# A change to a kernel

A Trainium2 kernel in Tile. Each change is traced through the code before it is run; then its result is given, and at the end why.

## The inputs

The reference program's inputs, by name, type and shape:

~~~text
L0_attn_x: float32 [4, 512, 128]
L0_attn_W_in: float32 [256, 128]
L0_attn_conv_w: float32 [128, 1, 5]
L0_attn_conv_b: float32 [128]
L0_attn_a_param: float32 [128]
L0_attn_W_out: float32 [128, 128]
L0_attn_ln_w: float32 [128]
L0_attn_ln_b: float32 [128]
L0_ffn_router_W: float32 [128, 8]
L0_ffn_router_b: float32 [8]
L0_ffn_W1: float32 [8, 128, 512]
L0_ffn_b1: float32 [8, 512]
L0_ffn_W2: float32 [8, 512, 128]
L0_ffn_b2: float32 [8, 128]
L1_attn_Wq: float32 [128, 1024]
L1_attn_Wk: float32 [128, 512]
L1_attn_Wv: float32 [128, 512]
L1_attn_Wo: float32 [1024, 128]
L1_ffn_Wqkv: float32 [6, 128, 3072]
L1_ffn_q_scale: float32 [6, 64]
L1_ffn_k_scale: float32 [6, 64]
L1_ffn_Wo: float32 [6, 1024, 128]
L1_ffn_ln_g: float32 [6, 128]
L1_ffn_ln_b: float32 [6, 128]
L1_ffn_W1: float32 [6, 128, 682]
L1_ffn_b1: float32 [6, 682]
L1_ffn_W2: float32 [6, 341, 128]
L1_ffn_b2: float32 [6, 128]
~~~

## The kernel

This version passes the check below. Parts that the changes do not touch are left out, as marked.

~~~python
from contextlib import ExitStack
import concourse.bass as bass
import concourse.tile as tile
from concourse import mybir
from concourse._compat import with_exitstack
from concourse.masks import make_identity
F32 = mybir.dt.float32
BF16 = mybir.dt.bfloat16
AF = mybir.ActivationFunctionType
ALU = mybir.AluOpType
AX = mybir.AxisListType
PSUM = bass.MemoryType.PSUM
P = 128
B, T, D = 4, 512, 128
NC = T // P
EPS = 1e-5
MASKED = -(2.0**100)
NE, DFF = 8, 512
NFC = DFF // P
NH, NKV = 8, 4
GSCALE = 128.0**-0.5
DEPTH, HEADS, DH, WIN = 6, 16, 64, 32
INNER = HEADS * DH
DI = 341
DI_CH = ((0, 128), (128, 128), (256, 85))
QB = 64
KB = WIN + QB
SW = WIN + P
QK_SCALE = 8.0
V_CONVW, V_CONVB, V_A, V_EB1 = 0, 5, 6, 7
V_LNG = V_EB1 + NE * NFC
V_LNB = V_LNG + DEPTH
V_B2 = V_LNB + DEPTH
V_B1 = V_B2 + DEPTH
NV = V_B1 + DEPTH * 6
R_LNW, R_LNB, R_RB = 0, 128, 256
R_QS = R_RB + NE
R_KS = R_QS + DEPTH * DH
NR = R_KS + DEPTH * DH
C_COS, C_SIN = 0, 512
C_ROT = 1024
C_DESC = C_ROT + 4 * NC * DH
NCONST = C_DESC + NE
M_BAND = 4 * KB
NM = 2 * M_BAND + T
@with_exitstack
def fused(ctx: ExitStack, tc: tile.TileContext, a: dict, out: bass.AP):
    nc = tc.nc
    cp = ctx.enter_context(tc.tile_pool(name="const", bufs=1))
    sm = ctx.enter_context(tc.tile_pool(name="small", bufs=4))
    xp = ctx.enter_context(tc.tile_pool(name="resid", bufs=1))
    pp = ctx.enter_context(tc.tile_pool(name="psum", bufs=2, space=PSUM))
    def psum(tag, name):
        return pp.tile([P, 2, 512] if tag == "S" else [P, 512], F32, tag=tag, name=name)
    turn = [0]
    def evac(o, i):
        turn[0] += 1
        if turn[0] % 3:
            nc.scalar.copy(o, i)
        else:
            nc.vector.tensor_copy(o, i)
    def chunks(x):
        return x.rearrange("p (c d) -> p c d", c=NC)
    vec = cp.tile([P, NV], F32, name="vec")
    row = cp.tile([P, NR], F32, name="row")
    cst = cp.tile([P, NCONST], F32, name="cst")
    ident = cp.tile([P, P], F32, name="ident")
    make_identity(nc, ident)
    ident_h = cp.tile([P, P], BF16, name="ident_h")
    nc.vector.tensor_copy(ident_h, ident)
    neg_half = cp.tile([P, 1], F32, name="neg_half")
    nc.vector.memset(neg_half, -0.5)
    mask_h = cp.tile([P, NM], BF16, name="mask_h")
    bands = [mask_h[:, i * M_BAND : (i + 1) * M_BAND] for i in range(2)]
    causal = mask_h[:, 2 * M_BAND :]
    def vcol(n, rows=P, base=0):
        return vec[base : base + rows, n : n + 1]
    xA = [xp.tile([P, NC, D], F32, name=f"xA{b}") for b in range(B)]
    def layernorm(o, i, tag):
        st = sm.tile([P, NC, 6], F32, tag="ln_st", name=f"st_{tag}")
        mv = sm.tile([P, NC, 2], F32, tag="ln_mv", name=f"mv_{tag}")
        rs = sm.tile([P, NC], F32, tag="ln_rs", name=f"rs_{tag}")
        for c in range(NC):
            nc.vector.bn_stats(st[:, c, :], i[:, c, :])
            nc.vector.bn_aggr(mv[:, c, :], st[:, c, :])
        nc.vector.tensor_scalar(rs, mv[:, :, 1], EPS, None, ALU.add)
        nc.gpsimd.tensor_tensor(rs, rs, neg_half.to_broadcast([P, NC]), ALU.pow)
        for c in range(NC):
            nc.vector.tensor_scalar(
                o[:, c, :], i[:, c, :], mv[:, c, 0:1], rs[:, c : c + 1], ALU.subtract, ALU.mult
            )
    def transposed(i, tag):
        tp = psum("tr", f"tp_{tag}")
        for c in range(NC):
            nc.tensor.transpose(tp[:, c * P : (c + 1) * P], i[:, c, :], ident)
        return tp
    lwp = ctx.enter_context(tc.tile_pool(name="w_l", bufs=2))
    before_l = ctx.enter_context(ExitStack())
    xq = before_l.enter_context(tc.tile_pool(name="resid_b", bufs=1))
    xB = [xq.tile([P, NC, D], F32, name=f"xB{b}") for b in range(B)]
    gwp = before_l.enter_context(tc.tile_pool(name="w_g", bufs=1))
    with ExitStack() as stage:
        wp = stage.enter_context(tc.tile_pool(name="w_a", bufs=1))
        wk = stage.enter_context(tc.tile_pool(name="a", bufs=2))
        win = wp.tile([P, 2 * D], F32, name="win")
        nc.sync.dma_start(win, a["win"])
        xT = wp.tile([P, B, T], F32, name="xT")
        x_in = []
        for b in range(B):
            nc.sync.dma_start(xT[:, b, :], a["xT"][:, b * T : (b + 1) * T])
            x_in.append(wp.tile([P, NC, D], F32, name=f"x_in{b}"))
            nc.scalar.dma_start(x_in[b], a["x"][b].rearrange("(c p) d -> p c d", p=P))
            if b == 0:
                nc.sync.dma_start(vec, a["vec"])
                wout = wp.tile([P, D], F32, name="wout")
                nc.scalar.dma_start(wout, a["wout"])
                nc.scalar.dma_start(row, a["row"].to_broadcast([P, NR]))
        rw = wp.tile([P, NE], F32, name="rw")
        nc.scalar.dma_start(rw, a["rw"])
        eb2 = wp.tile([NE, D], F32, name="eb2")
# ... lines 121 to 123 left out
        ew1 = [wp.tile([P, DFF], F32, name=f"ew1_{e}") for e in range(NE)]
        ew2 = [wp.tile([P, NFC, D], F32, name=f"ew2_{e}") for e in range(NE)]
# ... lines 126 to 128 left out
        gwq = gwp.tile([P, NH * D], F32, name="gwq")
        nc.sync.dma_start(gwq, a["gwq"])
        gwk = gwp.tile([P, NKV * D], F32, name="gwk")
        nc.sync.dma_start(gwk, a["gwk"])
        gwv = gwp.tile([P, NKV * D], F32, name="gwv")
        nc.sync.dma_start(gwv, a["gwv"])
        gwo = gwp.tile([P, NH, D], F32, name="gwo")
        nc.sync.dma_start(gwo, a["gwo"].rearrange("(h p) d -> p h d", p=P))
        decay = wp.tile([P, 1], F32, name="decay")
# ... lines 138 to 140 left out
        def gated_scan(b):
# ... lines 142 to 145 left out
            g = wk.tile([P, T], F32, tag="g", name=f"g{b}")
            nc.scalar.activation(g, gate, AF.Sigmoid)
            vp = wk.tile([P, T + 4], F32, tag="vp", name=f"vp{b}")
# ... lines 149 to 151 left out
            v = wk.tile([P, T], F32, tag="v", name=f"v{b}")
# ... lines 153 to 158 left out
            y = wk.tile([P, T], F32, tag="y", name=f"y{b}")
# ... lines 160 to 163 left out
        def gated_out(b, y):
# ... lines 165 to 170 left out
            r = wk.tile([P, NC, D], F32, tag="r", name=f"r{b}")
            nc.vector.tensor_tensor(r, chunks(o), x_in[b], ALU.add)
            n = wk.tile([P, NC, D], F32, tag="n", name=f"n{b}")
# ... lines 174 to 185 left out
        def each(x):
            return x[:, :, None].to_broadcast([P, NC, NE])
        def route(b):
            x1T = wk.tile([P, T], F32, tag="x1T", name=f"x1T{b}", bufs=B)
# ... lines 190 to 196 left out
            pr = wk.tile([P, NC, NE], F32, tag="pr", name=f"pr{b}", bufs=B)
            sel = sm.tile([P, NC, NE], F32, tag="sel", name=f"sel{b}")
            m = sm.tile([P, NC], F32, tag="m", name=f"m{b}")
# ... lines 200 to 217 left out
            gT = wk.tile([NE, T], F32, tag="gT", name=f"gT{b}")
# ... lines 219 to 225 left out
            acc = wk.tile([P, NC, D], F32, tag="acc", name=f"acc{b}", bufs=B)
            nc.vector.tensor_tensor(acc, chunks(bias), xA[b], ALU.add)
            return x1T, pr, acc
        def expert_in(b, e, x1T):
            hT = wk.tile([P, NFC, T], F32, tag="hT", name=f"hT{b}_{e}")
# ... lines 231 to 240 left out
            return hT
        def expert_out(b, e, hT, pr, acc):
            y = psum("S", f"y{b}_{e}")
            for c in range(NC):
# ... lines 245 to 256 left out
        todo = [(b, e) for b in range(B) for e in range(NE)]
# ... lines 258 to 266 left out
    with ExitStack() as stage:
        wk = stage.enter_context(tc.tile_pool(name="g", bufs=2))
        def rotated(w, xT, tag):
            q = psum("mm", f"rq_{tag}")
            nc.tensor.matmul(q, lhsT=w, rhs=xT, start=True, stop=True)
            t1 = wk.tile([P, T], F32, tag="t1", name=f"t1_{tag}")
            t2 = wk.tile([P, T], F32, tag="t2", name=f"t2_{tag}")
            o = wk.tile([P, T], F32, tag="rot", name=f"rot_{tag}", bufs=6)
# ... lines 275 to 283 left out
        def project(b, h):
            if h == 0:
                x2T = wk.tile([P, T], F32, tag="x2T", name=f"x2T{b}")
                evac(x2T, transposed(xB[b], f"x2_{b}"))
                V = wk.tile([P, NC, NKV * D], F32, tag="V", name=f"V{b}")
                for c in range(NC):
                    v = psum("mm", f"v{b}_{c}")
                    nc.tensor.matmul(
                        v, lhsT=x2T[:, c * P : (c + 1) * P], rhs=gwv, start=True, stop=True
                    )
                    evac(V[:, c, :], v)
                oT = wk.tile([P, NH, T], F32, tag="oT", name=f"oT{b}", bufs=1)
                batch[b] = {"x": x2T, "V": V, "o": oT}
            s = batch[b]
            kv = h // (NH // NKV)
            if h % (NH // NKV) == 0:
                s["k", kv] = rotated(gwk[:, kv * D : (kv + 1) * D], s["x"], f"k{b}_{kv}")
            s["q", h] = rotated(gwq[:, h * D : (h + 1) * D], s["x"], f"q{b}_{h}")
        def softmax(b, h):
            s = batch[b]
            qT, kT = s["q", h], s["k", h // (NH // NKV)]
            m = sm.tile([P, NC], F32, tag="m", name=f"gm{b}_{h}")
            nb = sm.tile([P, NC], F32, tag="nb", name=f"gnb{b}_{h}")
            su = sm.tile([P, NC], F32, tag="su", name=f"gsu{b}_{h}")
            pr = wk.tile([P, NC, T], F32, tag="gpr", name=f"gp{b}_{h}")
            for i2 in range(NC // 2):
                S = psum("S", f"gs{b}_{h}_{i2}")
                for i1 in range(2):
                    i = 2 * i2 + i1
                    n = (i + 1) * P
                    sc = S[:, i1, 0:n]
                    nc.tensor.matmul(
                        sc, lhsT=ident_h, rhs=causal[:, T - n :], start=True, stop=False
                    )
                    nc.tensor.matmul(
                        sc, lhsT=qT[:, i * P : n], rhs=kT[:, 0:n], start=False, stop=True
                    )
                    nc.vector.tensor_reduce(m[:, i : i + 1], sc, AX.X, ALU.max)
                    nc.vector.tensor_scalar(
                        nb[:, i : i + 1], m[:, i : i + 1], -GSCALE, None, ALU.mult
                    )
                    nc.scalar.activation(
                        pr[:, i, 0:n], sc, AF.Exp, bias=nb[:, i : i + 1], scale=GSCALE,
                        accum_out=su[:, i : i + 1],
                    )
            nc.vector.reciprocal(su, su)
            for i in range(NC):
                n = (i + 1) * P
                nc.vector.tensor_scalar(
                    pr[:, i, 0:n], pr[:, i, 0:n], su[:, i : i + 1], None, ALU.mult
                )
            s["p", h] = pr
        def weigh(b, h):
            s = batch[b]
            kv = h // (NH // NKV)
            pr = s["p", h]
            o = psum("mm", f"go{b}_{h}")
            pT = []
            for j in range(NC + 1):
                if j < NC:
                    pt = psum("tr", f"gpt{b}_{h}_{j}")
                    for i in range(j, NC):
                        nc.tensor.transpose(
                            pt[:, i * P : (i + 1) * P], pr[:, i, j * P : (j + 1) * P], ident
                        )
                    pT.append(wk.tile([P, T], F32, tag="pT", name=f"gpT{b}_{h}_{j}", bufs=4))
                    evac(pT[j][:, j * P :], pt[:, j * P :])
                if j:
                    k = j - 1
                    nc.tensor.matmul(
                        o[:, k * P :], lhsT=s["V"][:, k, kv * D : (kv + 1) * D],
                        rhs=pT[k][:, k * P :], start=k == 0, stop=k == NC - 1,
                    )
            evac(s["o"][:, h, :], o)
            if h < NH - 1:
                return
            y = psum("mm", f"gy{b}")
            for c in range(NC):
                for k in range(NH):
                    nc.tensor.matmul(
                        y[:, c * P : (c + 1) * P], lhsT=s["o"][:, k, c * P : (c + 1) * P],
                        rhs=gwo[:, k, :], start=k == 0, stop=k == NH - 1,
                    )
            r = wk.tile([P, NC, D], F32, tag="r", name=f"gr{b}")
            nc.vector.tensor_tensor(r, chunks(y), xB[b], ALU.add)
            layernorm(xA[b], r, f"g{b}")
        todo = [(b, h) for b in range(B) for h in range(NH)]
# ... lines 371 to 378 left out
    with ExitStack() as stage:
        sp = stage.enter_context(tc.tile_pool(name="l_state", bufs=1))
        wk = stage.enter_context(tc.tile_pool(name="l", bufs=2))
        sA = [sp.tile([P, T + 1], F32, name=f"sA{b}") for b in range(B)]
        HALVES = ((0, 0), (64, 1))
        def half(b, h):
            lo, off = HALVES[h]
            return sA[b][lo : lo + 64, off : off + T]
# ... lines 387 to 391 left out
        vr = [sp.tile([P, HEADS, DH + 1], F32, name=f"vr{i}") for i in range(2)]
        vk = [[sp.tile([KB, HEADS, DH + 1], F32, name=f"vk{i}_{k}") for k in range(2)] for i in range(2)]
        for v in vr:
            nc.vector.memset(v[:, :, DH : DH + 1], 1.0)
        for v in vk:
            nc.vector.memset(v[0], 0.0)
        def weights(l):
            w = {}
            w["qkv"] = lwp.tile([P, 3 * INNER], F32, tag="wqkv", name=f"wqkv{l}")
            w["o"] = lwp.tile([P, INNER // P, D], F32, tag="wo", name=f"lwo{l}")
            w["1"] = lwp.tile([P, 2 * DI], F32, tag="w1", name=f"lw1{l}")
            w["2"] = lwp.tile([P, 3, D], F32, tag="w2", name=f"lw2{l}")
            nc.sync.dma_start(w["qkv"], a["lwqkv"][l])
            nc.sync.dma_start(w["o"], a["lwo"][l].rearrange("(c p) d -> p c d", p=P))
            nc.sync.dma_start(w["1"], a["lw1"][l])
            nc.sync.dma_start(
                w["2"][:, 0:2, :], a["lw2"][l, 0:256, :].rearrange("(c p) d -> p c d", p=P)
            )
            nc.sync.dma_start(w["2"][0:85, 2, :], a["lw2"][l, 256:DI, :])
            w["rot"] = lwp.tile([P, 4, NC, DH], F32, tag="rot", name=f"rot{l}")
            for k in range(4):
                s0 = (R_QS if k < 2 else R_KS) + l * DH
                s = row[:, s0 : s0 + DH]
                src = cst[:, C_ROT + k * NC * DH : C_ROT + (k + 1) * NC * DH]
                src = src.rearrange("p (c d) -> p c d", c=NC)
                if k % 2 == 0:
                    nc.gpsimd.tensor_tensor(
                        w["rot"][:, k], src, s[:, None, :].to_broadcast([P, NC, DH]), ALU.mult
                    )
                else:
                    for to, of in ((0, 32), (32, 0)):
                        nc.gpsimd.tensor_tensor(
                            w["rot"][:, k, :, to : to + 32], src[:, :, to : to + 32],
                            s[:, None, of : of + 32].to_broadcast([P, NC, 32]), ALU.mult,
                        )
            return w
        def heads(x):
            return x.rearrange("p (h d) -> p h d", d=DH)
        def swapped(x):
            return x.rearrange("p (h two d) -> p h two d", two=2, d=32)
        class Chunk:
            def __init__(self, n, l, b, c, w, last, oT):
                self.b, self.c, self.w, self.last, self.oT = b, c, w, last, oT
                self.tag = f"{l}_{b}_{c}"
                self.cols = slice(c * P, (c + 1) * P)
                self.xs = sA[b][:, self.cols]
                self.V = vr[n % 2]
                self.VK = vk[n % 2]
                self.ss = sm.tile([P, 2 * HEADS], F32, tag="ss", name=f"ss{self.tag}")
                self.rot = {}
                self.S = {}
                self.soft = {}
                self.pT = {}
            def rotate(self, j):
                tag = f"{self.tag}_{j}"
                q = psum("mm", f"q{tag}")
                nc.tensor.matmul(
                    q, lhsT=self.xs, rhs=self.w["qkv"][:, j * 512 : (j + 1) * 512],
                    start=True, stop=True,
                )
                sq = wk.tile([P, 512], F32, tag="sq", name=f"sq{tag}")
                nc.scalar.activation(sq, q, AF.Square)
                nc.vector.tensor_reduce(
                    self.ss[:, j * 8 : j * 8 + 8], heads(sq), AX.X, ALU.add
                )
                cs = self.w["rot"][:, 2 * (j // 2), self.c, :]
                sn = self.w["rot"][:, 2 * (j // 2) + 1, self.c, :]
                t1 = wk.tile([P, 512], F32, tag="t1", name=f"lt1{tag}")
                t2 = wk.tile([P, 512], F32, tag="t2", name=f"lt2{tag}")
                nc.vector.tensor_tensor(
                    heads(t1), heads(q), cs[:, None, :].to_broadcast([P, 8, DH]), ALU.mult
                )
                sn = sn.rearrange("p (two d) -> p two d", two=2)
                nc.vector.tensor_tensor(
                    swapped(t2), swapped(q)[:, :, ::-1, :],
                    sn[:, None].to_broadcast([P, 8, 2, 32]), ALU.mult,
                )
                self.rot[j] = wk.tile([P, 512], F32, tag="rotd", name=f"ro{tag}", bufs=5)
                nc.gpsimd.tensor_tensor(self.rot[j], t1, t2, ALU.add)
            def norms(self, j, name, square):
                r = sm.tile([P, HEADS], F32, tag=name, name=f"{name}{self.tag}")
                nc.vector.tensor_scalar(
                    r, self.ss[:, j * HEADS : (j + 1) * HEADS], 1e-24, square, ALU.max, ALU.mult
                )
                nc.gpsimd.tensor_tensor(r, r, neg_half.to_broadcast([P, HEADS]), ALU.pow)
                return r
            def scale_keys(self):
                r = self.norms(1, "rk", 1.0)
                for j in range(2):
                    k = heads(self.rot[2 + j])
                    nc.gpsimd.tensor_tensor(
                        k, k, r[:, j * 8 : j * 8 + 8, None].to_broadcast([P, 8, DH]), ALU.mult
                    )
            def scale_queries(self):
                self.rq = self.norms(0, "rn", QK_SCALE**-2)
            def values(self):
                for j in range(2):
                    v = psum("mm", f"lv{self.tag}_{j}")
                    nc.tensor.matmul(
                        v, lhsT=self.xs, rhs=self.w["qkv"][:, (4 + j) * 512 : (5 + j) * 512],
                        start=True, stop=True,
                    )
                    nc.scalar.copy(self.V[:, j * 8 : j * 8 + 8, 0:DH], heads(v))
                if self.c:
                    nc.sync.dma_start(self.VK[0][0:WIN], self.last.V[P - WIN :])
                nc.sync.dma_start(self.VK[0][WIN:], self.V[0:QB])
                nc.sync.dma_start(self.VK[1], self.V[QB - WIN :])
            def turn(self):
                self.qT = wk.tile([P, HEADS // 2, P], F32, tag="qT", name=f"qT{self.tag}")
                self.kT = wk.tile([P, HEADS // 2, SW], F32, tag="kT", name=f"kT{self.tag}")
                if self.c:
                    nc.gpsimd.tensor_copy(self.kT[:, :, 0:WIN], self.last.kT[:, :, P:])
                else:
                    nc.gpsimd.memset(self.kT[:, :, 0:WIN], 0.0)
                for j in (2, 3, 0, 1):
                    tp = transposed(chunks(self.rot[j]), f"r{self.tag}_{j}")
                    if j < 2:
                        to = self.qT[:, 4 * j : 4 * j + 4, :]
                    else:
                        to = self.kT[:, 4 * j - 8 : 4 * j - 4, WIN:]
                    (nc.vector.tensor_copy if j == 2 else nc.scalar.copy)(to, chunks(tp))
            def scores(self):
                for g in range(2):
                    self.S[g] = psum("S", f"ls{self.tag}_{g}")[:, :, 0 : 4 * KB]
                    for par in range(2):
                        nc.tensor.matmul(
                            self.S[g][:, par], lhsT=ident_h, rhs=bands[min(self.c, 1)],
                            start=True, stop=False,
                        )
                for g in range(2):
                    S = self.S[g].rearrange("p a (s k) -> p a s k", s=4)
                    for s in range(4):
                        for blk in range(2):
                            for par in range(2):
                                lo, to = par * 64, blk * QB
                                nc.tensor.matmul(
                                    S[to : to + QB, par, s, :],
                                    lhsT=self.qT[lo : lo + 64, 4 * g + s, to : to + QB],
                                    rhs=self.kT[lo : lo + 64, 4 * g + s, to : to + KB],
                                    start=False, stop=s == 3,
                                )
                    self.S[g] = S
            def softmax(self, g):
                gt, S = f"{self.tag}_{g}", self.S[g]
                m = sm.tile([P, 4, 2], F32, tag="lm", name=f"lm{gt}")
                nc.vector.tensor_reduce(
                    m.rearrange("p s a -> p a s"), S, AX.X, ALU.max, negate=True
                )
                nb = sm.tile([P, 8], F32, tag="lnb", name=f"lnb{gt}")
                nc.vector.tensor_tensor(
                    nb, m.rearrange("p s a -> p (s a)"), self.rq[:, 8 * g : 8 * g + 8], ALU.mult
                )
                pr = wk.tile([P, 8, KB], F32, tag="lp", name=f"lp{gt}")
                for i in range(8):
                    nc.scalar.activation(
                        pr[:, i, :], S[:, i % 2, i // 2, :], AF.Exp,
                        bias=nb[:, i : i + 1], scale=self.rq[:, 8 * g + i : 8 * g + i + 1],
                    )
                self.soft[g] = pr
            def flip(self, g):
                pr = self.soft[g]
                pT = wk.tile([KB, 8, P], F32, tag="lpT", name=f"lpT{self.tag}_{g}")
                for k in range(2):
                    pt = psum("tr", f"lpt{self.tag}_{g}_{k}")
                    for i in range(4):
                        nc.tensor.transpose(
                            pt[0:KB, i * P : (i + 1) * P], pr[:, 4 * k + i, :], ident
                        )
                    (nc.scalar.copy if k else nc.vector.tensor_copy)(
                        pT[:, 4 * k : 4 * k + 4, :], chunks(pt[0:KB, :])
                    )
                self.pT[g] = pT
            def weigh(self, g):
                pT = self.pT[g]
                for k in range(2):
                    gt = f"{self.tag}_{g}_{k}"
                    o = psum("mm", f"lo{gt}")
                    o = o[:, 0 : 4 * (DH + 1)].rearrange("p (h d) -> p h d", h=4)
                    for i in range(4):
                        h = 8 * g + 4 * k + i
                        for blk in range(2):
                            to = blk * QB
                            nc.tensor.matmul(
                                o[to : to + QB, i, :], lhsT=pT[:, 4 * k + i, to : to + QB],
                                rhs=self.VK[blk][:, h, :], start=True, stop=True,
                            )
                    r = sm.tile([P, 4], F32, tag="lr", name=f"lr{gt}")
                    nc.vector.reciprocal(r, o[:, :, DH])
                    h0 = (8 * g + 4 * k) * DH
                    nc.vector.tensor_tensor(
                        heads(self.on[:, h0 : h0 + 256]), o[:, :, 0:DH],
                        r[:, :, None].to_broadcast([P, 4, DH]), ALU.mult,
                    )
            def finish(self):
                for j in range(2):
                    tp = transposed(chunks(self.on[:, j * 512 : (j + 1) * 512]), f"on{self.tag}_{j}")
                    nc.scalar.copy(self.oT[:, 4 * j : 4 * j + 4, self.cols], chunks(tp))
        def feedforward(l, b, w, oT):
            tag = f"{l}_{b}"
            y = psum("mm", f"ly{tag}")
            for j in range(INNER // P):
                nc.tensor.matmul(
                    y, lhsT=w["o"][:, j, :], rhs=oT[:, j, :], start=j == 0, stop=j == INNER // P - 1
                )
            for h in range(2):
                nc.vector.tensor_tensor(half(b, h), y[h * 64 : h * 64 + 64, :], half(b, h), ALU.add)
            yield
            tp = transposed(chunks(sA[b][:, 0:T]), f"f{tag}")
            n = wk.tile([P, NC, D], F32, tag="fn", name=f"fn{tag}")
            layernorm(n, chunks(tp), f"f{tag}")
            yield
            tp = transposed(n, f"fb{tag}")
            xn = wk.tile([P, T], F32, tag="xn", name=f"xn{tag}")
            nc.scalar.activation(xn, tp, AF.Identity, bias=vcol(V_LNB + l), scale=vcol(V_LNG + l))
            yield
            hT = wk.tile([P, 3, T], F32, tag="fh", name=f"fh{tag}", bufs=1)
            two = psum("S", f"fg{tag}")
            gates = [two[:, 0, :], two[:, 1, :], psum("mm", f"fg2{tag}")]
            for gate, (f0, fn) in zip(gates, DI_CH):
                nc.tensor.matmul(
                    gate[0:fn, :], lhsT=w["1"][:, DI + f0 : DI + f0 + fn], rhs=xn,
                    start=True, stop=True,
                )
            for k, (gate, (f0, fn)) in enumerate(zip(gates, DI_CH)):
                nc.scalar.activation(
                    hT[0:fn, k, :], gate[0:fn, :], AF.Gelu, bias=vcol(V_B1 + l * 6 + 3 + k, fn)
                )
            yield
            for k, (f0, fn) in enumerate(DI_CH):
                av = psum("mm", f"fa{tag}_{k}")
                nc.tensor.matmul(
                    av[0:fn, :], lhsT=w["1"][:, f0 : f0 + fn], rhs=xn, start=True, stop=True
                )
                nc.vector.scalar_tensor_tensor(
                    hT[0:fn, k, :], av[0:fn, :], vcol(V_B1 + l * 6 + k, fn), hT[0:fn, k, :],
                    ALU.add, ALU.mult,
                )
            yield
            y = psum("mm", f"fy{tag}")
            for k, (_, fn) in enumerate(DI_CH):
                nc.tensor.matmul(
                    y, lhsT=w["2"][0:fn, k, :], rhs=hT[0:fn, k, :], start=k == 0, stop=k == 2
                )
            if l == DEPTH - 1:
                xf = wk.tile([P, T], F32, tag="xn", name=f"xf{b}")
            for h in range(2):
                lo = h * 64
                nc.vector.scalar_tensor_tensor(
                    half(b, h) if l < DEPTH - 1 else xf[lo : lo + 64, :], y[lo : lo + 64, :],
                    vcol(V_B2 + l, 64, lo), half(b, h), ALU.add, ALU.add,
                )
            if l < DEPTH - 1:
                return
            yield
            tp = transposed(chunks(xf), f"xf{b}")
            nc.vector.tensor_tensor(xA[b], chunks(tp), xA[b], ALU.add)
            n = wk.tile([P, NC, D], F32, tag="fn", name=f"ln{b}")
            layernorm(n, xA[b], f"z{b}")
            nc.sync.dma_start(out[b].rearrange("(c p) d -> p c d", p=P), n)
        todo = [(l, b, c) for l in range(DEPTH) for b in range(B) for c in range(NC)]
        ws = {0: weights(0)}
        steps = []
        def advance():
            if steps:
                try:
                    next(steps[0])
                except StopIteration:
                    steps.pop(0)
        def chunk(n, last):
            l, b, c = todo[n]
            oT = last.oT if c else None
            if not c:
                oT = wk.tile([P, HEADS // 2, T], F32, tag="oT", name=f"loT{l}_{b}", bufs=1)
            return Chunk(n, l, b, c, ws[l], last, oT)
        def after(x, l):
            x.finish()
            yield
            if x.c == NC - 1:
                yield from feedforward(l, x.b, x.w, x.oT)
        def on(x):
            x.on = wk.tile([P, INNER], F32, tag="on", name=f"on{x.tag}")
        now = chunk(0, None)
        for j in (2, 3, 0, 1):
            now.rotate(j)
        now.scale_keys()
        now.scale_queries()
        now.values()
        now.turn()
        now.scores()
        for n, (l, b, c) in enumerate(todo):
            if (b, c) == (1, 0) and l + 1 < DEPTH:
                ws[l + 1] = weights(l + 1)
            nxt = chunk(n + 1, now) if n + 1 < len(todo) else None
            on(now)
            now.softmax(0)
            if nxt:
                nxt.rotate(2)
                nxt.rotate(3)
                nxt.scale_keys()
            advance()
            now.softmax(1)
            now.flip(0)
            if nxt:
                nxt.rotate(0)
            now.weigh(0)
            advance()
            now.flip(1)
            if nxt:
                nxt.rotate(1)
                nxt.scale_queries()
            now.weigh(1)
            advance()
            if nxt:
                nxt.values()
                nxt.turn()
                nxt.scores()
            advance()
            steps.append(after(now, l))
            now = nxt
        while steps:
            advance()
def _constants(np):
    f = np.float32
    c = np.zeros((P, NCONST), f)
    inv = f(1.0) / f(10000.0) ** (np.arange(0, D, 2, dtype=f) / f(D))
    fr = np.outer(np.arange(T, dtype=f), inv)
    c[:, C_COS : C_COS + T] = np.concatenate([np.cos(fr), np.cos(fr)], -1).T
    c[:, C_SIN : C_SIN + T] = np.concatenate([np.sin(fr), -np.sin(fr)], -1).T
    hd = np.arange(0, DH, 2, dtype=f)
    inv = f(1.0) / f(10000.0) ** (hd / f(DH))
    t = np.arange(T, dtype=f)
    fr = t[:, None] * inv[None, :]
    base = (hd + f(0.4 * DH)) / f(1.4 * DH)
    sc = base[None, :] ** ((t - f(T // 2)) / f(WIN // 2))[:, None]
    tables = []
    for s in (sc, f(1.0) / sc):
        cos, sin = np.cos(fr) * s, np.sin(fr) * s
        tables += [np.concatenate([cos, cos], -1), np.concatenate([-sin, sin], -1)]
    rot = np.stack(tables).astype(f).reshape(4, NC, P, DH).transpose(2, 0, 1, 3)
    c[:, C_ROT : C_ROT + 4 * NC * DH] = rot.reshape(P, -1)
    c[:, C_DESC : C_DESC + NE] = np.arange(NE, 0, -1)
    return c
def _masks(np):
    q = np.arange(P)[:, None]
    i, k = q % QB, np.arange(KB)[None, :]
    band = np.where((k < i) | (k > i + WIN), MASKED, 0.0)
    first = np.where((q < QB) & (k < WIN), MASKED, band)
    k = np.arange(-(T - P), P)[None, :]
    causal = np.where(q < k, MASKED, 0.0)
    m = np.concatenate([np.tile(first, (1, 4)), np.tile(band, (1, 4)), causal], 1)
    return m.astype(mybir.dt.np(BF16))
def _layout(np, i):
    def per_feature(v):
        return np.ascontiguousarray(np.asarray(v).reshape(-1, P).T)
    b1 = np.zeros((DEPTH, 2, 3 * P), np.float32)
    b1[:, :, :DI] = np.asarray(i["L1_ffn_b1"]).reshape(DEPTH, 2, DI)
    vec = [
        np.asarray(i["L0_attn_conv_w"]).reshape(D, 5),
# ... lines 750 to 782 left out
def kernel(**inputs):
# ... lines 784 to 788 left out
    for name, v in _layout(np, inputs).items():
        arrays[f"in_{name}_dram"] = v
        aps[name] = nc.dram_tensor(
            f"in_{name}_dram", v.shape, mybir.dt.from_np(v.dtype), kind="ExternalInput"
        ).ap()
    out = nc.dram_tensor("out_0_dram", (B, T, D), F32, kind="ExternalOutput").ap()
# ... lines 795 to 799 left out
~~~

## The check

Each version is built for the chip and then run in the instruction-level simulator with its race detector on. The run must end, and the outputs must be finite and agree with the reference within bounds. A version can fail by a data race, a semaphore race, a deadlock, NaN or inf, wrong values, a read of memory that it has not written, or a refusal by the build. The simulator fills memory that was never written with NaN and refuses most reads of bytes that still belong to an earlier tile. Tile gives a tile its slot at its first write; tiles of one tag take their slots in the order in which the code first writes them, while other ready work may be reordered; a deadlock over slots is found when the kernel is built.

## Change 1, to the kernel above

~~~diff
--- before.py
+++ after.py
@@ -429,19 +429,22 @@
             return x.rearrange("p (h d) -> p h d", d=DH)
         def swapped(x):
             return x.rearrange("p (h two d) -> p h two d", two=2, d=32)
+        def move(engine, o, i):
+            (nc.vector.tensor_copy if engine is nc.vector else nc.scalar.copy)(o, i)
         class Chunk:
-            def __init__(self, n, l, b, c, w, last, oT):
-                self.b, self.c, self.w, self.last, self.oT = b, c, w, last, oT
+            def __init__(self, n, l, b, c, w, last):
+                self.l, self.b, self.c, self.w, self.last = l, b, c, w, last
                 self.tag = f"{l}_{b}_{c}"
-                self.cols = slice(c * P, (c + 1) * P)
-                self.xs = sA[b][:, self.cols]
+                self.xs = sA[b][:, c * P : (c + 1) * P]
                 self.V = vr[n % 2]
                 self.VK = vk[n % 2]
                 self.ss = sm.tile([P, 2 * HEADS], F32, tag="ss", name=f"ss{self.tag}")
                 self.rot = {}
                 self.S = {}
-                self.soft = {}
+                self.nb = {}
+                self.P = {}
                 self.pT = {}
+                self.on = {}
             def rotate(self, j):
                 tag = f"{self.tag}_{j}"
                 q = psum("mm", f"q{tag}")
@@ -449,11 +452,6 @@
                     q, lhsT=self.xs, rhs=self.w["qkv"][:, j * 512 : (j + 1) * 512],
                     start=True, stop=True,
                 )
-                sq = wk.tile([P, 512], F32, tag="sq", name=f"sq{tag}")
-                nc.scalar.activation(sq, q, AF.Square)
-                nc.vector.tensor_reduce(
-                    self.ss[:, j * 8 : j * 8 + 8], heads(sq), AX.X, ALU.add
-                )
                 cs = self.w["rot"][:, 2 * (j // 2), self.c, :]
                 sn = self.w["rot"][:, 2 * (j // 2) + 1, self.c, :]
                 t1 = wk.tile([P, 512], F32, tag="t1", name=f"lt1{tag}")
@@ -466,8 +464,13 @@
                     swapped(t2), swapped(q)[:, :, ::-1, :],
                     sn[:, None].to_broadcast([P, 8, 2, 32]), ALU.mult,
                 )
-                self.rot[j] = wk.tile([P, 512], F32, tag="rotd", name=f"ro{tag}", bufs=5)
+                self.rot[j] = wk.tile([P, 512], F32, tag="rotd", name=f"ro{tag}", bufs=6)
                 nc.gpsimd.tensor_tensor(self.rot[j], t1, t2, ALU.add)
+                sq = wk.tile([P, 512], F32, tag="sq", name=f"sq{tag}")
+                nc.scalar.activation(sq, q, AF.Square)
+                nc.vector.tensor_reduce(
+                    self.ss[:, j * 8 : j * 8 + 8], heads(sq), AX.X, ALU.add
+                )
             def norms(self, j, name, square):
                 r = sm.tile([P, HEADS], F32, tag=name, name=f"{name}{self.tag}")
                 nc.vector.tensor_scalar(
@@ -484,55 +487,50 @@
                     )
             def scale_queries(self):
                 self.rq = self.norms(0, "rn", QK_SCALE**-2)
-            def values(self):
-                for j in range(2):
-                    v = psum("mm", f"lv{self.tag}_{j}")
-                    nc.tensor.matmul(
-                        v, lhsT=self.xs, rhs=self.w["qkv"][:, (4 + j) * 512 : (5 + j) * 512],
-                        start=True, stop=True,
-                    )
-                    nc.scalar.copy(self.V[:, j * 8 : j * 8 + 8, 0:DH], heads(v))
+            def values(self, j):
+                v = psum("mm", f"lv{self.tag}_{j}")
+                nc.tensor.matmul(
+                    v, lhsT=self.xs, rhs=self.w["qkv"][:, (4 + j) * 512 : (5 + j) * 512],
+                    start=True, stop=True,
+                )
+                nc.scalar.copy(self.V[:, j * 8 : j * 8 + 8, 0:DH], heads(v))
+            def spread(self):
                 if self.c:
                     nc.sync.dma_start(self.VK[0][0:WIN], self.last.V[P - WIN :])
                 nc.sync.dma_start(self.VK[0][WIN:], self.V[0:QB])
                 nc.sync.dma_start(self.VK[1], self.V[QB - WIN :])
-            def turn(self):
+            def window(self):
                 self.qT = wk.tile([P, HEADS // 2, P], F32, tag="qT", name=f"qT{self.tag}")
                 self.kT = wk.tile([P, HEADS // 2, SW], F32, tag="kT", name=f"kT{self.tag}")
                 if self.c:
                     nc.gpsimd.tensor_copy(self.kT[:, :, 0:WIN], self.last.kT[:, :, P:])
                 else:
                     nc.gpsimd.memset(self.kT[:, :, 0:WIN], 0.0)
-                for j in (2, 3, 0, 1):
-                    tp = transposed(chunks(self.rot[j]), f"r{self.tag}_{j}")
-                    if j < 2:
-                        to = self.qT[:, 4 * j : 4 * j + 4, :]
-                    else:
-                        to = self.kT[:, 4 * j - 8 : 4 * j - 4, WIN:]
-                    (nc.vector.tensor_copy if j == 2 else nc.scalar.copy)(to, chunks(tp))
-            def scores(self):
-                for g in range(2):
-                    self.S[g] = psum("S", f"ls{self.tag}_{g}")[:, :, 0 : 4 * KB]
-                    for par in range(2):
-                        nc.tensor.matmul(
-                            self.S[g][:, par], lhsT=ident_h, rhs=bands[min(self.c, 1)],
-                            start=True, stop=False,
-                        )
-                for g in range(2):
-                    S = self.S[g].rearrange("p a (s k) -> p a s k", s=4)
-                    for s in range(4):
-                        for blk in range(2):
-                            for par in range(2):
-                                lo, to = par * 64, blk * QB
-                                nc.tensor.matmul(
-                                    S[to : to + QB, par, s, :],
-                                    lhsT=self.qT[lo : lo + 64, 4 * g + s, to : to + QB],
-                                    rhs=self.kT[lo : lo + 64, 4 * g + s, to : to + KB],
-                                    start=False, stop=s == 3,
-                                )
-                    self.S[g] = S
-            def softmax(self, g):
-                gt, S = f"{self.tag}_{g}", self.S[g]
+            def turn(self, j, engine):
+                tp = transposed(chunks(self.rot[j]), f"r{self.tag}_{j}")
+                if j < 2:
+                    to = self.qT[:, 4 * j : 4 * j + 4, :]
+                else:
+                    to = self.kT[:, 4 * j - 8 : 4 * j - 4, WIN:]
+                move(engine, to, chunks(tp))
+            def scores(self, g):
+                gt = f"{self.tag}_{g}"
+                S = psum("S", f"ls{gt}")[:, :, 0 : 4 * KB]
+                for par in range(2):
+                    nc.tensor.matmul(
+                        S[:, par], lhsT=ident_h, rhs=bands[min(self.c, 1)], start=True, stop=False
+                    )
+                S = S.rearrange("p a (s k) -> p a s k", s=4)
+                for s in range(4):
+                    for blk in range(2):
+                        for par in range(2):
+                            lo, to = par * 64, blk * QB
+                            nc.tensor.matmul(
+                                S[to : to + QB, par, s, :],
+                                lhsT=self.qT[lo : lo + 64, 4 * g + s, to : to + QB],
+                                rhs=self.kT[lo : lo + 64, 4 * g + s, to : to + KB],
+                                start=False, stop=s == 3,
+                            )
                 m = sm.tile([P, 4, 2], F32, tag="lm", name=f"lm{gt}")
                 nc.vector.tensor_reduce(
                     m.rearrange("p s a -> p a s"), S, AX.X, ALU.max, negate=True
@@ -541,67 +539,66 @@
                 nc.vector.tensor_tensor(
                     nb, m.rearrange("p s a -> p (s a)"), self.rq[:, 8 * g : 8 * g + 8], ALU.mult
                 )
-                pr = wk.tile([P, 8, KB], F32, tag="lp", name=f"lp{gt}")
+                self.S[g], self.nb[g] = S, nb
+                self.P[g] = wk.tile([P, 8, KB], F32, tag="lp", name=f"lp{gt}")
+            def exponentials(self, g, of):
+                for i in of:
+                    nc.scalar.activation(
+                        self.P[g][:, i, :], self.S[g][:, i % 2, i // 2, :], AF.Exp,
+                        bias=self.nb[g][:, i : i + 1],
+                        scale=self.rq[:, 8 * g + i : 8 * g + i + 1],
+                    )
+            def flip(self, g, k, engine):
+                if k == 0:
+                    self.pT[g] = wk.tile([KB, 8, P], F32, tag="lpT", name=f"lpT{self.tag}_{g}")
+                pt = psum("tr", f"lpt{self.tag}_{g}_{k}")
+                for i in range(4):
+                    nc.tensor.transpose(
+                        pt[0:KB, i * P : (i + 1) * P], self.P[g][:, 4 * k + i, :], ident
+                    )
+                move(engine, self.pT[g][:, 4 * k : 4 * k + 4, :], chunks(pt[0:KB, :]))
+            def weigh(self, g):
+                gt = f"{self.tag}_{g}"
+                o = psum("S", f"lo{gt}")[:, :, 0 : 4 * (DH + 1)]
+                o = o.rearrange("p a (h d) -> p a h d", h=4)
                 for i in range(8):
-                    nc.scalar.activation(
-                        pr[:, i, :], S[:, i % 2, i // 2, :], AF.Exp,
-                        bias=nb[:, i : i + 1], scale=self.rq[:, 8 * g + i : 8 * g + i + 1],
-                    )
-                self.soft[g] = pr
-            def flip(self, g):
-                pr = self.soft[g]
-                pT = wk.tile([KB, 8, P], F32, tag="lpT", name=f"lpT{self.tag}_{g}")
-                for k in range(2):
-                    pt = psum("tr", f"lpt{self.tag}_{g}_{k}")
-                    for i in range(4):
-                        nc.tensor.transpose(
-                            pt[0:KB, i * P : (i + 1) * P], pr[:, 4 * k + i, :], ident
+                    for blk in range(2):
+                        to = blk * QB
+                        nc.tensor.matmul(
+                            o[to : to + QB, i // 4, i % 4, :],
+                            lhsT=self.pT[g][:, i, to : to + QB],
+                            rhs=self.VK[blk][:, 8 * g + i, :], start=True, stop=True,
                         )
-                    (nc.scalar.copy if k else nc.vector.tensor_copy)(
-                        pT[:, 4 * k : 4 * k + 4, :], chunks(pt[0:KB, :])
-                    )
-                self.pT[g] = pT
-            def weigh(self, g):
-                pT = self.pT[g]
-                for k in range(2):
-                    gt = f"{self.tag}_{g}_{k}"
-                    o = psum("mm", f"lo{gt}")
-                    o = o[:, 0 : 4 * (DH + 1)].rearrange("p (h d) -> p h d", h=4)
-                    for i in range(4):
-                        h = 8 * g + 4 * k + i
-                        for blk in range(2):
-                            to = blk * QB
-                            nc.tensor.matmul(
-                                o[to : to + QB, i, :], lhsT=pT[:, 4 * k + i, to : to + QB],
-                                rhs=self.VK[blk][:, h, :], start=True, stop=True,
-                            )
-                    r = sm.tile([P, 4], F32, tag="lr", name=f"lr{gt}")
-                    nc.vector.reciprocal(r, o[:, :, DH])
-                    h0 = (8 * g + 4 * k) * DH
-                    nc.vector.tensor_tensor(
-                        heads(self.on[:, h0 : h0 + 256]), o[:, :, 0:DH],
-                        r[:, :, None].to_broadcast([P, 4, DH]), ALU.mult,
-                    )
-            def finish(self):
-                for j in range(2):
-                    tp = transposed(chunks(self.on[:, j * 512 : (j + 1) * 512]), f"on{self.tag}_{j}")
-                    nc.scalar.copy(self.oT[:, 4 * j : 4 * j + 4, self.cols], chunks(tp))
-        def feedforward(l, b, w, oT):
+                r = sm.tile([P, 2, 4], F32, tag="lr", name=f"lr{gt}")
+                nc.vector.reciprocal(r, o[:, :, :, DH])
+                self.on[g] = wk.tile([P, 512], F32, tag="on", name=f"on{gt}", bufs=4)
+                nc.vector.tensor_tensor(
+                    self.on[g].rearrange("p (a h d) -> p a h d", a=2, h=4), o[:, :, :, 0:DH],
+                    r[:, :, :, None].to_broadcast([P, 2, 4, DH]), ALU.mult,
+                )
+            def lift(self, j):
+                if j == 0:
+                    self.oT = wk.tile([P, HEADS // 2, P], F32, tag="oT", name=f"oT{self.tag}")
+                tp = transposed(chunks(self.on[j]), f"on{self.tag}_{j}")
+                nc.scalar.copy(self.oT[:, 4 * j : 4 * j + 4, :], chunks(tp))
+            def project(self):
+                y = psum("mm", f"ly{self.tag}")[:, 0:P]
+                for j in range(INNER // P):
+                    nc.tensor.matmul(
+                        y, lhsT=self.w["o"][:, j, :], rhs=self.oT[:, j, :],
+                        start=j == 0, stop=j == INNER // P - 1,
+                    )
+                for h in range(2):
+                    to = half(self.b, h)[:, self.c * P : (self.c + 1) * P]
+                    nc.vector.tensor_tensor(to, y[h * 64 : h * 64 + 64, :], to, ALU.add)
+        def feedforward(l, b, w):
             tag = f"{l}_{b}"
-            y = psum("mm", f"ly{tag}")
-            for j in range(INNER // P):
-                nc.tensor.matmul(
-                    y, lhsT=w["o"][:, j, :], rhs=oT[:, j, :], start=j == 0, stop=j == INNER // P - 1
-                )
-            for h in range(2):
-                nc.vector.tensor_tensor(half(b, h), y[h * 64 : h * 64 + 64, :], half(b, h), ALU.add)
-            yield
             tp = transposed(chunks(sA[b][:, 0:T]), f"f{tag}")
-            n = wk.tile([P, NC, D], F32, tag="fn", name=f"fn{tag}")
+            n = wk.tile([P, NC, D], F32, tag="fn", name=f"fn{tag}", bufs=1)
             layernorm(n, chunks(tp), f"f{tag}")
             yield
             tp = transposed(n, f"fb{tag}")
-            xn = wk.tile([P, T], F32, tag="xn", name=f"xn{tag}")
+            xn = wk.tile([P, T], F32, tag="xn", name=f"xn{tag}", bufs=1)
             nc.scalar.activation(xn, tp, AF.Identity, bias=vcol(V_LNB + l), scale=vcol(V_LNG + l))
             yield
             hT = wk.tile([P, 3, T], F32, tag="fh", name=f"fh{tag}", bufs=1)
@@ -626,14 +623,14 @@
                     hT[0:fn, k, :], av[0:fn, :], vcol(V_B1 + l * 6 + k, fn), hT[0:fn, k, :],
                     ALU.add, ALU.mult,
                 )
-            yield
+                yield
             y = psum("mm", f"fy{tag}")
             for k, (_, fn) in enumerate(DI_CH):
                 nc.tensor.matmul(
                     y, lhsT=w["2"][0:fn, k, :], rhs=hT[0:fn, k, :], start=k == 0, stop=k == 2
                 )
             if l == DEPTH - 1:
-                xf = wk.tile([P, T], F32, tag="xn", name=f"xf{b}")
+                xf = wk.tile([P, T], F32, tag="xn", name=f"xf{b}", bufs=1)
             for h in range(2):
                 lo = h * 64
                 nc.vector.scalar_tensor_tensor(
@@ -645,11 +642,14 @@
             yield
             tp = transposed(chunks(xf), f"xf{b}")
             nc.vector.tensor_tensor(xA[b], chunks(tp), xA[b], ALU.add)
-            n = wk.tile([P, NC, D], F32, tag="fn", name=f"ln{b}")
+            n = wk.tile([P, NC, D], F32, tag="fn", name=f"ln{b}", bufs=1)
             layernorm(n, xA[b], f"z{b}")
             nc.sync.dma_start(out[b].rearrange("(c p) d -> p c d", p=P), n)
         todo = [(l, b, c) for l in range(DEPTH) for b in range(B) for c in range(NC)]
         ws = {0: weights(0)}
+        traced = nc.cur_bb.bb.instructions
+        first = len(traced)
+        made = []
         steps = []
         def advance():
             if steps:
@@ -657,59 +657,86 @@
                     next(steps[0])
                 except StopIteration:
                     steps.pop(0)
-        def chunk(n, last):
-            l, b, c = todo[n]
-            oT = last.oT if c else None
-            if not c:
-                oT = wk.tile([P, HEADS // 2, T], F32, tag="oT", name=f"loT{l}_{b}", bufs=1)
-            return Chunk(n, l, b, c, ws[l], last, oT)
-        def after(x, l):
-            x.finish()
-            yield
-            if x.c == NC - 1:
-                yield from feedforward(l, x.b, x.w, x.oT)
-        def on(x):
-            x.on = wk.tile([P, INNER], F32, tag="on", name=f"on{x.tag}")
-        now = chunk(0, None)
-        for j in (2, 3, 0, 1):
-            now.rotate(j)
-        now.scale_keys()
-        now.scale_queries()
-        now.values()
-        now.turn()
-        now.scores()
-        for n, (l, b, c) in enumerate(todo):
-            if (b, c) == (1, 0) and l + 1 < DEPTH:
-                ws[l + 1] = weights(l + 1)
-            nxt = chunk(n + 1, now) if n + 1 < len(todo) else None
-            on(now)
-            now.softmax(0)
-            if nxt:
-                nxt.rotate(2)
-                nxt.rotate(3)
-                nxt.scale_keys()
-            advance()
-            now.softmax(1)
-            now.flip(0)
-            if nxt:
-                nxt.rotate(0)
-            now.weigh(0)
-            advance()
-            now.flip(1)
-            if nxt:
-                nxt.rotate(1)
-                nxt.scale_queries()
-            now.weigh(1)
-            advance()
-            if nxt:
-                nxt.values()
-                nxt.turn()
-                nxt.scores()
-            advance()
-            steps.append(after(now, l))
-            now = nxt
+        def at(i):
+            return made[i] if 0 <= i < len(made) else None
+        for i in range(len(todo) + 4):
+            if i < len(todo):
+                l, b, c = todo[i]
+                if (b, c) == (2, 0) and l + 1 < DEPTH:
+                    ws[l + 1] = weights(l + 1)
+                made.append(Chunk(i, l, b, c, ws[l], at(i - 1)))
+            xa, xb, xc, xd, xe = (at(i - k) for k in (4, 3, 2, 1, 0))
+            k = (i - 4) % NC
+            if xd:
+                xd.window()
+            if xc:
+                xc.flip(0, 0, nc.vector)
+            if xe:
+                xe.rotate(2)
+            if xc:
+                xc.flip(0, 1, nc.scalar)
+            if xa:
+                xa.project()
+                if xa.c == NC - 1:
+                    steps.append(feedforward(xa.l, xa.b, xa.w))
+                k = (xa.c + 1) % NC
+            if xd:
+                xd.turn(2, nc.scalar)
+            if xe:
+                xe.rotate(3)
+                xe.scale_keys()
+            if xd:
+                xd.turn(0, nc.scalar)
+            if xc:
+                xc.weigh(0)
+            if xb:
+                xb.lift(0)
+            if xd:
+                xd.scores(0)
+            if xe:
+                xe.rotate(0)
+            if xd:
+                xd.exponentials(0, range(8))
+            if xc:
+                xc.flip(1, 0, nc.vector)
+            if k in (0, 2):
+                advance()
+            if xc:
+                xc.flip(1, 1, nc.vector)
+            if k in (1, 2, 3):
+                advance()
+            if xd:
+                xd.turn(3, nc.scalar)
+            if xe:
+                xe.rotate(1)
+                xe.scale_queries()
+            if xd:
+                xd.turn(1, nc.scalar)
+            if xc:
+                xc.weigh(1)
+            if xb:
+                xb.lift(1)
+            if xd:
+                xd.scores(1)
+            if xe:
+                xe.values(0)
+            if xd:
+                xd.exponentials(1, range(4))
+            if k in (0, 2):
+                advance()
+            if xe:
+                xe.values(1)
+                xe.spread()
+            if xd:
+                xd.exponentials(1, range(4, 8))
         while steps:
             advance()
+        order = mybir.DependencyInfo(mybir.DependencyClass.NoSync, mybir.DependencyReason.DATA)
+        last = {}
+        for ins in traced[first:]:
+            if ins.engine in last:
+                tc.add_manual_dep(ins, last[ins.engine].name, order, reason="the order written")
+            last[ins.engine] = ins
 def _constants(np):
     f = np.float32
     c = np.zeros((P, NCONST), f)
~~~

### Trace

1. Hunks in order.
- `move` helper: chooses `nc.vector.tensor_copy` or `nc.scalar.copy`.
- `__init__`: drops `cols`, `soft` and `oT`; adds `l`, `nb`, `P` and `on`.
- `rotate`: squares come after the rotation; tag "rotd" goes from 5 to 6 bufs.
- `values(j)`/`spread`, `window`/`turn(j, engine)`: splits of `values` and `turn`.
- `scores(g)`: one S tile plus max and bias; `exponentials` writes tag "lp".
- `flip(g, k, engine)`: one `tr` bank each. `weigh(g)`: output moves from "mm" to an "S" tile; "on" becomes four [P, 512] tiles.
- `lift`/`project`: "oT" is per chunk, 2 bufs; the residual add is per chunk.
- `feedforward`: loses its projection; tags "fn" and "xn" go to 1 buf; a yield after each `av`.
- Main loop: five-deep pipeline; weights load at `(b, c) == (2, 0)`; then a chain of manual edges.

2. Does `project` overwrite tokens still to be read? `half(b, 1)` is `sA[b][64:128, 1:513]`, so chunk c writes columns c*128+1 to (c+1)*128 on the upper rows, one of which lies in the next chunk's `xs`. `xs` of chunk n is read only in trip n (`rotate`, `values`). Chunk 0 of a batch projects in trip 4b+4; chunk 3 of that batch reads in trip 4b+3. The largest column written is 512, inside T+1 = 513. `made.append(Chunk(i, ...))` together with `at(i - 4)` fixes that distance of four.

3. Does the feedforward finish before the next layer reads `sA[b]`? For l < 5 the generator resumes seven times: layernorm, xn, gates, three `av`, output. It is appended in trip 16l+4b+7, with k = (3+1)%4 = 0. Advances: k=0 gives two (first and third sites), k=1 one, k=2 three, k=3 one; total seven. It ends in trip 16l+4b+10; the next append is in trip +11, and layer l+1 reads the batch in trip 16l+4b+16. The last layer needs eight, so its queue slips, but no later layer reads it and `while steps` drains it. The count fits with nothing to spare per batch, and six trips to spare before the reader.

4. Weight slots, bufs=2: layer l+1 takes the slots of l-1 in trip 16l+8. The last `project` of l-1 is in trip 16(l-1)+15+4 = 16l+3; its last feedforward (b=3) ends in trip 16(l-1)+12+10 = 16l+6. Trip 16l+4, where the old condition would have fired, would have been too early; `(b, c) == (2, 0)` avoids that. Layer 5 loads nothing because of `l + 1 < DEPTH`.

5. Are `vr` and `vk`, two of each, enough at the new distance? Chunk n fills them in trip n and `weigh` reads `vk` in trip n+2, when chunk n+2 refills index n%2. In that trip `xc.weigh(0)` and `xc.weigh(1)` both stand before `xe.values(0)` and `xe.spread()`. `self.last.V` is read by `spread` in trip n+1, before that refill. For c=0 the first 32 rows of `VK[0]` are zeros or an older chunk's finite values, n even, `vk[0]` memset; the `first` mask covers them. `VK[1]` is written whole, 96 rows.

6. SBUF slots for ring or free-list reuse.
- "rotd", six: order 2, 3, 0, 1. In a trip, e.0 is the seventh counted from d.2 and follows `xd.turn(2)`; e.1 follows `xd.turn(3)`.
- "lp", two: first written in `exponentials`. d.P[0] needs c.P[0]'s slot, both of whose flips stand earlier; d.P[1] comes after both `flip(1, ...)`.
- "lpT", two: flip(0), weigh(0), flip(1), weigh(1). "on", four: at most three live.
- "oT", two: `lift` in trip n+3, `project` at the head of trip n+4, before the next `lift`.
- "kT", two: `window` copies from `last.kT`, finished by `turn(3)` a trip earlier; the older slot's last reader was the preceding `window` and its scores.
- "rn", four: used one trip later. "ss" only within its trip.
- "fn", "xn", one: n is last read by the transposes of the second step, xn by the third `av`, before xf is first written. Generators run one at a time.
Reuse always follows the last reader in the written order.

7. PSUM: S 2×2 banks, mm 2, tr 2, eight in all. S in a trip: weigh(0), scores(0), perhaps `two`, weigh(1), scores(1), perhaps `two`. A weigh tile and `two` are consumed at once, scores(0) by `exponentials(0, range(8))` before flip(1). At the third advance, scores(1) is half read and `two` may take only the other slot, already evacuated. No third S tile is live.

8. Accumulation in `scores`: the mask matmul has start over all 128 rows of bank par; the eight score matmuls of that bank add with start=False. Row tiles lo=0 and lo=64 go to different par, so to different banks, as the Trainium skill requires of concurrent row tiles. In `weigh` each matmul is a group of its own on disjoint columns, so clearing the bits of a finished neighbour costs nothing. `4 * (DH + 1)` = 260 columns fit a bank.

9. Does `scores(0)` read unturned heads? g=0 uses slots 0 to 3: kT from j=2, qT from j=0, both turned before it. g=1 uses j=3 and j=1, turned before `scores(1)`. Keys were scaled in trip n by `scale_keys` after rotate(2) and rotate(3), which fill ss[16:32]; `rq` follows rotate(0) and rotate(1). Closed by the call order in the loop.

10. Indices: head i sits at S[:, i % 2, i // 2], P[:, i], pT[:, i], `VK[blk][:, 8 * g + i, :]`, o[i//4, i%4], on column 64*i. `lift(j)` puts on[j] in oT[4j:4j+4], the order `w["o"]` had. `r` [P,2,4] broadcasts over 64. One PSUM input per VectorE instruction. GpSimd touches only SBUF.

11. Names: instance `self.P` does not hide the global P in methods, and `last = {}` is assigned after all chunks are made, with no closure reading it.

12. Manual edges: `tc.add_manual_dep(ins, last[ins.engine].name, ...)` goes from each instruction to the one before it on its engine. Could that make a cycle? Data edges also point backwards, and steps 4 to 7 show that slots are released before they are wanted in the written order, so that order satisfies everything. The edges are NoSync and remove no wait.

13. Space: oT 16 KiB to 8, "fn" and "xn" each lose 2 KiB, "rotd" gains 2, "on" stays 8. The total shrinks.

14. Weighing: no fault was found. The riskiest access is `spread` refilling `vk[n % 2]` in the trip in which chunk n-2 is weighed, closed by `xc.weigh(1)` standing before `xe.spread()`; next is the exact seven advances. A residual risk is how the builder takes the manual edges over `traced`. The forecast is a pass.

Verdict before the run: it passes the check (chance of passing: 86 in 100).

### Result

The version passed the check.

## Why change 1 passed

A near version deadlocked:

~~~text
DeadlockException: Deadlock detected!
Tile lw22_9234 (needed by I-9238, InstDMACopy from kernel.py::407) is waiting for a slot of tag 'w2' of pool 'w_l' (bufs=2); all of that tag's slots are held by lw20_4425, lw21_5110.
If the tiles on a line above must be live at the same time, raise bufs= for their tag or give some of them another tag.
  line 822, in kernel: with tile.TileContext(nc) as tc:
~~~

From that version to this one:

~~~diff
--- before.py
+++ after.py
@@ -663,5 +663,5 @@
             if i < len(todo):
                 l, b, c = todo[i]
-                if (b, c) == (1, 0) and l + 1 < DEPTH:
+                if (b, c) == (2, 0) and l + 1 < DEPTH:
                     ws[l + 1] = weights(l + 1)
                 made.append(Chunk(i, l, b, c, ws[l], at(i - 1)))
~~~

The deciding place is the weight prefetch. Tag "w2" has two slots, so `weights(l + 1)` needs the slot of layer l-1, whose last reader is the feedforward of batch 3. For layer 0 that generator is appended in trip 19 and advances twice in trip 19, once in trip 20 and three times in trip 21. The seventh resume, which reads `w["2"]`, comes in trip 22.

`(b, c) == (2, 0)` loads layer 2 in trip 24, after that reader. The near version's `(1, 0)` loads it in trip 20. The closing loop with `add_manual_dep` fixes the order on each engine. The w1 slot can still clear, since its last matmul is in trip 21. The w2 DMA then waits for trip 22, while trip 20's `spread` DMAs stand behind it on the sync queue. In trip 22 `xc.weigh(0)` needs chunk 20's `VK` from that `spread` and stands before the advance that would release lw20. This likely cycle fits the message: lw22 waits, lw20 and lw21 hold the slots.

The deciding rule comes from the code and the message: in a fixed order, a slot's last reader must not stand behind work that waits, directly or through a queue, for that slot's next first write.

On a chip. No chip run of this version is shown, and a pass in the simulator leaves that open.

The trace in hindsight. The forecast was right. Step 4 decided it: it computed that the last feedforward of layer l-1 ends in trip 16l+6, that the load comes in trip 16l+8, and that trip 16l+4 "would have been too early", which is the near version exactly. Step 3's seven advances give those trips. No step's conclusion is false, but step 8's "disjoint columns" is: the two `blk` matmuls of one head in `weigh` share their columns and differ in partitions, in different quadrants, so neither clears the other's bits. Step 12 closed the manual edges by saying the written order "satisfies everything", without following the sync queue through `spread` to `weigh`. Step 14 ranked the `vk` refill as riskiest, though the weight load is the place the near version broke. The pass settles step 14's doubt about the builder's handling of the manual edges for this version.

To carry over. When a change deepens a pipeline and fixes each engine's order, compute the trip of the last reader of every prefetched weight slot and compare it with the trip of the load that reuses it. Also list what queues behind that load.
